# A change to a kernel

A Trainium2 kernel in raw Bass. Each change is traced through the code before it is run; then its result is given, and at the end why.

## The inputs

From the reference program:

~~~python
kernel_name = 'mk_xattn_seq_d2_seqx_r2_f9e0b3'
~~~

The reference program's inputs, by name, type and shape:

~~~text
x: float32 [64, 256, 512]
ctx_512: float32 [64, 256, 256]
L0_xattn_Wq: float32 [512, 512]
L0_xattn_bq: float32 [512]
L0_xattn_Wk: float32 [256, 512]
L0_xattn_bk: float32 [512]
L0_xattn_Wv: float32 [256, 512]
L0_xattn_bv: float32 [512]
L0_xattn_Wo: float32 [512, 512]
L0_xattn_bo: float32 [512]
L1_xattn_Wq: float32 [512, 512]
L1_xattn_bq: float32 [512]
L1_xattn_Wk: float32 [256, 512]
L1_xattn_bk: float32 [512]
L1_xattn_Wv: float32 [256, 512]
L1_xattn_bv: float32 [512]
L1_xattn_gamma: float32 [512]
L1_xattn_beta: float32 [512]
~~~

## The kernel

This version passes the check below. Parts that the changes do not touch are left out, as marked.

~~~python
import concourse.bass as bass
from concourse import mybir
from contextlib import ExitStack
P = 128
NSEQ, S, D, L = 64, 256, 512, 256
H = 512
PAIRS = NSEQ // 2
DT, LT, HT, ST = D // P, L // P, H // P, S // P
# ... lines 9 to 17 stand in the diff
SC_FRONT = ["S0a", "S0b"]
class Ring:
    def __init__(self, front, body):
        self.front, self.body = front, body
        self.last = [n for n in body if n not in front or n in ("G2", "G3")]
# ... lines 23 to 26 left out
    def number(self, name, i, last=False):
        if i is None:
            return self.index(name, i, last)
        return i * len(self.body) + (len(self.front) + self.index(name, i, last))
    def bank(self, name, i, last=False):
        return self.index(name, i, last) % 2
TP, PJ, SC, OT = (Ring(TP_FRONT, TP_BODY), Ring(PJ_FRONT, PJ_BODY), Ring(SC_FRONT, SC_BODY),
                  Ring([], OT_BODY))
def build(nc, x, ctxt, Wq0, bq0, Wk0, Wv0, bv0, Wo0, bo0, Wq1, Wk1, bk1, Wv1, bv1, gamma, beta, out):
# ... lines 36 to 38 left out
    c_v = ctxt.rearrange("(n s) (p q) d -> n p s (q d)", s=2, q=ST)
    o_v = out.rearrange("(n s) (p q) d -> n p s (q d)", s=2, q=ST)
    with ExitStack() as stack:
        def sb(name, shape, dt=f32):
            return stack.enter_context(nc.sbuf_tensor(name, shape, dt))
        def split(name, shape):
            return [sb(name + "_hi", shape, f32r), sb(name + "_lo", shape, f32r)]
        def sem(name):
            return stack.enter_context(nc.semaphore(name))
        ident = sb("ident", [P, P])
        A0 = split("A0", [P, DT, L])
# ... lines 50 to 57 stand in the diff
        bv1_b = sb("bv1_b", [P, D])
        gamma_b = sb("gamma_b", [P, D])
        beta_b = sb("beta_b", [P, D])
        bcol = sb("bcol", [P, 3, HT])
        half = sb("half", [P, 2 * ST])
        X = sb("X", [P, 2 * ST, D])
        R = [sb(f"R{n}", [P, 2 * ST, D]) for n in range(2)]
        Y = sb("Y", [P, 2 * ST, D])
        C = sb("C", [P, 2 * ST, L])
# ... lines 67 to 71 left out
        E0 = sb("E0", [P, 2 * ST, S])
        PT = split("PT", [P, 2, ST, S])
        PcT = split("PcT", [P, 2, LT, S])
        yT = split("yT", [P, 2, DT, S])
# ... lines 76 to 85 stand in the diff
        ve, rstd, nmu, nmr = (sb(n, [P, 4]) for n in ("ve", "rstd", "nmu", "nmr"))
        bank = [stack.enter_context(nc.psum_tensor(f"bank{n}", [P, 512], f32)) for n in range(8)]
        tp_bank, pj_bank, sc_bank, ot_bank = bank[0:2], bank[2:4], bank[4:6], bank[6:8]
        w_in = [sem(f"w_in{n}") for n in range(7)]
        b_in = sem("b_in")
        const_set = sem("const_set")
        su_full = sem("su_full")
        su_act, su_dve = sem("su_act"), sem("su_dve")
        x_in, c_in, y_out = sem("x_in"), sem("c_in"), sem("y_out")
        tp_full, tp_hi, tp_free = sem("tp_full"), sem("tp_hi"), sem("tp_free")
        pj_full, pj_hi, pj_free = sem("pj_full"), sem("pj_hi"), sem("pj_free")
        sc_full, sc_free = sem("sc_full"), sem("sc_free")
        ot_full, ot_free = sem("ot_full"), sem("ot_free")
        neg_max = sem("neg_max")
        rz1_set = sem("rz1_set")
# ... lines 101 to 108 stand in the diff
        Y_mul = sem("Y_mul")
# ... lines 110 to 122 stand in the diff
        block = stack.enter_context(nc.Block())
        def fp(ap):
            return ap.bitcast(f32)
        @block.sync
        def _(sp):
            def rows(a):
                return a.rearrange("(t p) n -> p t n", p=P)
            sp.dma_start(WqN, rows(Wq0)).then_inc(w_in[0], 16)
# ... lines 131 to 142 stand in the diff
                first = isinstance(n, int) and n == 1
                sp.wait_ge(tp_full, TP.number("cT1", None if first else n - 2) + 1)
                sp.wait_ge(Cs_set, n)
                sp.dma_start(C[:, :, :].rearrange("p (s q) l -> p s (q l)", s=2), c_v[n]).then_inc(c_in, 16)
                sp.wait_ge(R_set, n)
                sp.dma_start(X[:, :, :].rearrange("p (s q) d -> p s (q d)", s=2), x_v[n]).then_inc(x_in, 16)
            def store(i):
# ... lines 150 to 167 stand in the diff
                for n, s in enumerate(src):
                    last = nc.tensor.transpose(dst[:, n * P:(n + 1) * P], s, ident[:, :])
                return last
            pe.wait_ge(const_set, 2)
            pe.wait_ge(w_in[0], 16)
            for h in range(HT):
                transposes(bank[h], [WqN[:, d, h::HT] for d in range(DT)]).then_inc(su_full, 1)
            pe.wait_ge(w_in[1], 16)
            for h in range(0, HT, 2):
                transposes(bank[4 + h // 2], [WkN[:, l, k::HT] for k in (h, h + 1)
                                              for l in range(LT)]).then_inc(su_full, 1)
            pe.wait_ge(w_in[2], 16)
            for h in range(0, HT, 2):
                transposes(bank[6 + h // 2], [WvN[:, l, k::HT] for k in (h, h + 1)
                                              for l in range(LT)]).then_inc(su_full, 1)
            pe.wait_ge(su_act, 4)
            pe.wait_ge(su_dve, 3)
# ... lines 185 to 191 left out
            pe.wait_ge(b_in, 7 * 16)
# ... lines 193 to 208 left out
            pe.wait_ge(su_dve, 10)
            pe.wait_ge(w_in[4], 16)
            for h in range(HT):
                transposes(bank[h], [WqN[:, d, h::HT] for d in range(DT)]).then_inc(su_full, 1)
            pe.wait_ge(w_in[5], 16)
            for h in range(0, HT, 2):
                transposes(bank[4 + h // 2], [WkN[:, l, k::HT] for k in (h, h + 1)
                                              for l in range(LT)]).then_inc(su_full, 1)
            pe.wait_ge(su_act, 11)
            pe.wait_ge(su_dve, 12)
# ... lines 219 to 221 left out
                                            start=(h == 0), stop=(h == HT - 1))
            last.then_inc(su_full, 1)
            for d in range(DT):
                for h in range(HT):
# ... lines 226 to 232 stand in the diff
                    pe.wait_ge(free, k - 1)
            def tp(name, i, last, src):
                take(TP, name, i, last, tp_free)
                transposes(tp_bank[TP.bank(name, i, last)], src).then_inc(tp_full, 1)
            def tp_ready(name, i, last):
                pe.wait_ge(tp_free, TP.number(name, i, last) + 1)
            def pj_ready(name, i, last):
                pe.wait_ge(pj_free, PJ.number(name, i, last) + 1)
            def cT_(l, i):
                tp(f"cT{l}", i, False, [C[:, r, l * P:(l + 1) * P] for r in range(4)])
            def xT_(d, i):
                tp(f"xT{d}", i, False, [X[:, r, d * P:(d + 1) * P] for r in range(4)])
            def u_(l, i):
                take(PJ, f"u{l}", i, False, pj_free)
                product(pj_bank[PJ.bank(f"u{l}", i)][:, :], lambda a, t: A0[a][:, t, l * P:(l + 1) * P],
                        lambda b, t: xT[b][:, t, :], DT).then_inc(pj_full, 1)
            def G_(d, i, last):
                take(PJ, f"G{d}", i, last, pj_free)
                product(pj_bank[PJ.bank(f"G{d}", i, last)][:, :],
                        lambda a, t: A1T[a][:, t, d * P:(d + 1) * P],
                        lambda b, t: cT[b][:, t, :], LT).then_inc(pj_full, 1)
# ... lines 254 to 269 left out
            def Pc_(s, i, last, par):
                name = "P" + "ab"[s]
                tp_ready("PT" + "ab"[s], i, last)
                if s == 0:
                    pe.wait_ge(Cs_set, i + 1)
                take(PJ, name, i, last, pj_free)
                for l in range(LT):
                    done = product(pj_bank[PJ.bank(name, i, last)][:, l * S:(l + 1) * S],
                                   lambda a, t: Cs[par][a][:, 2 * s + t, l * P:(l + 1) * P],
                                   lambda b, t: PT[b][:, s, t, :], ST)
                done.then_inc(pj_full, 1)
            def out_(r, i, last):
                s, q = divmod(r, ST)
                if q == 0:
                    pj_ready("P" + "ab"[s], i, last)
                take(OT, f"out{r}", i, last, ot_free)
                product(ot_bank[OT.bank(f"out{r}", i)][:, :], lambda a, t: PcT[a][:, s, t, q * P:(q + 1) * P],
                        lambda b, t: Bv[b][:, t, :], LT).then_inc(ot_full, 1)
            def yT_(s, n, i, last):
                pe.wait_ge(ot_free, OT.number(f"out{2 * s + 1}", i, last) + 1)
                tp(f"yT{'ab'[s]}{n}", i, last, [R_(i, last)[:, 2 * s + q, d * P:(d + 1) * P]
                                                for d in (2 * n, 2 * n + 1) for q in range(ST)])
            def S1_(s, i, last):
# ... lines 293 to 297 left out
                for m in range(ST):
                    c = s * S + m * P
                    done = product(sc_bank[SC.bank(name, i, last)][:, m * S:(m + 1) * S],
                                   lambda a, t: G[a][:, t, c:c + P],
                                   lambda b, t: yT[b][:, s, t, :], DT)
                done.then_inc(sc_full, 1)
            def wc_(s, i, last, par):
                name = "w" + "ab"[s]
                pe.wait_ge(w_lo, 2 * i + (s + 1))
                take(PJ, name, i, last, pj_free)
                for l in range(LT):
                    done = product(pj_bank[PJ.bank(name, i, last)][:, l * S:(l + 1) * S],
                                   lambda a, t: Cs[par][a][:, 2 * s + t, l * P:(l + 1) * P],
                                   lambda b, t: w[b][:, s, t, :], ST)
# ... lines 312 to 332 stand in the diff
            pe.wait_ge(c_in, 16)
            cT_(0, None)
            cT_(1, None)
# ... lines 336 to 346 left out
            def body(i, par, last):
                R_now[0] = R[par]
                PT_(0, i, last)
# ... lines 350 to 398 stand in the diff
            body(1, 1, False)
            with pe.Fori(1, PAIRS // 2 - 1) as j:
                body(2 * j, 0, False)
                body(2 * j + 1, 1, False)
# ... lines 403 to 405 left out
        def _(act):
            def copy(dst, src, **kw):
                return nc.scalar.activation(dst, src, ACT.Copy, **kw)
            for n, v in enumerate((bq0, bv0, bk1)):
                act.dma_start(bcol[:, n, :], v.rearrange("(p t) -> p t", p=P)).then_inc(b_in, 16)
            for dst, v in ((c1_b, bo0), (bv1_b, bv1), (gamma_b, gamma), (beta_b, beta)):
                act.dma_start(dst[:, :], v.rearrange("(a n) -> a n", a=1).to_broadcast([P, D])
                              ).then_inc(b_in, 16)
            for h in range(HT):
                act.wait_ge(su_full, h + 1)
                copy(WqT[:, h, :], bank[h][:, :]).then_inc(su_act, 1)
            act.wait_ge(su_full, 10)
            for n in range(2):
                copy(A0[0][:, 2 * n:2 * n + 2, :], bank[n][:, :].rearrange("p (a b) -> p a b", a=2),
                     scale=SCALE).then_inc(su_act, 1)
            act.wait_ge(su_full, 12)
            copy(Bv[0][:, 0, :], bank[4][:, :])
            copy(Bv[0][:, 1, :], bank[5][:, :]).then_inc(su_act, 1)
            for h in range(HT):
                act.wait_ge(su_full, 14 + h)
                copy(WqT[:, h, :], bank[h][:, :]).then_inc(su_act, 1)
            act.wait_ge(w_in[6], 16)
            copy(V1[0][:, :, :], WvN).then_inc(su_act, 1)
# ... lines 429 to 438 stand in the diff
                src = pj_bank[PJ.bank(name, i, last)][:, :]
                if bias is None:
# ... lines 441 to 450 stand in the diff
                                                sc_bank[SC.bank(name, i, last)][:, q * S:(q + 1) * S],
                                                ACT.Exp, bias=nmax[:, r:r + 1], accum_out=Z[:, r:r + 1])
                done.then_inc(sc_free, 1)
            def w_(s, i):
                act.wait_ge(rz1_set, 2 * i + (s + 1))
                for m in range(ST):
                    r = 2 * s + m
# ... lines 458 to 473 stand in the diff
                    if not (isinstance(i, int) and i == 0):
                        act.wait_ge(y_out, 16 * i)
                nc.scalar.activation(Y[:, r, :], R[par][:, r, :], ACT.Identity, bias=nmr[:, r:r + 1],
                                     scale=rstd[:, r:r + 1]).then_inc(Y_set, 1)
            def context(i, par):
                act.wait_ge(c_in, 16 * i + 16)
                if not (isinstance(i, int) and i < 2):
                    act.wait_ge(pj_full, PJ.number("wb", i - 2) + 1)
                copy(Cs[par][0][:, :, :], C[:, :, :]).then_inc(Cs_hi, 1)
            def cT_(l, i):
                tp(f"cT{l}", i, False, cT[0][:, l, :])
            def xT_(d, i):
                tp(f"xT{d}", i, False, xT[0][:, d, :])
            def u_(l, i):
                pj(f"u{l}", i, False, uT[0][:, l, :], c0[:, l:l + 1])
            def G_(d, i, last):
# ... lines 490 to 497 stand in the diff
                xT_(d, None)
            u_(0, None)
# ... lines 500 to 549 stand in the diff
                body(2 * j, 0, False)
                body(2 * j + 1, 1, False)
            body(PAIRS - 2, 0, False)
            body(PAIRS - 1, 1, True)
            for r in range(4):
                normalise(r, PAIRS - 1, 1)
        @block.vector
        def _(dve):
# ... lines 558 to 563 stand in the diff
                nc.vector.tensor_copy(WkT[:, h:h + 2, :], bank[4 + h // 2][:, :].rearrange(
# ... lines 565 to 571 stand in the diff
                dve.wait_ge(su_full, 7 + h // 2)
                nc.vector.tensor_copy(WvT[:, h:h + 2, :], bank[6 + h // 2][:, :].rearrange(
                    "p (a b) -> p a b", a=2)).then_inc(su_dve, 1)
            for n in range(2):
                dve.wait_ge(su_act, 5 + n)
                nc.vector.scalar_tensor_tensor(
                    A0[1][:, 2 * n:2 * n + 2, :].rearrange("p a b -> p (a b)"), bank[n][:, :], SCALE,
                    fp(A0[0][:, 2 * n:2 * n + 2, :].rearrange("p a b -> p (a b)")),
                    ALU.mult, ALU.subtract).then_inc(su_dve, 1)
            dve.wait_ge(su_full, 11)
            nc.vector.tensor_scalar(c0[:, :], bank[2][:, 0:LT], SCALE, None, ALU.mult).then_inc(su_dve, 1)
            dve.wait_ge(su_act, 7)
            minus(Bv[1][:, 0, :], bank[4][:, :], Bv[0][:, 0, :])
            minus(Bv[1][:, 1, :], bank[5][:, :], Bv[0][:, 1, :]).then_inc(su_dve, 1)
            dve.wait_ge(su_full, 13)
            nc.vector.tensor_tensor(c1_b[:, :], bank[3][:, :], c1_b[:, :], ALU.add).then_inc(su_dve, 1)
            for h in range(0, HT, 2):
                dve.wait_ge(su_full, 18 + h // 2)
                nc.vector.tensor_copy(WkT[:, h:h + 2, :], bank[4 + h // 2][:, :].rearrange(
                    "p (a b) -> p a b", a=2)).then_inc(su_dve, 1)
            dve.wait_ge(su_act, 12)
            minus(V1[1][:, :, :], WvN, V1[0][:, :, :]).then_inc(su_dve, 1)
            for l in range(LT):
                dve.wait_ge(su_act, 13 + l)
                nc.vector.scalar_tensor_tensor(A1T[1][:, l, :], bank[6 + l][:, :], SCALE,
                                               fp(A1T[0][:, l, :]), ALU.mult, ALU.subtract
# ... lines 598 to 605 stand in the diff
            def pj(name, i, last, dst, hi, bias=None):
                dve.wait_ge(pj_hi, PJ.number(name, i, last) + 1)
                src = pj_bank[PJ.bank(name, i, last)][:, :]
                if bias is None:
                    minus(dst, src, hi).then_inc(pj_free, 1)
                else:
                    nc.vector.scalar_tensor_tensor(dst, src, bias, fp(hi), ALU.add, ALU.subtract
                                                   ).then_inc(pj_free, 1)
            def maxima(layer, s, i, last):
                name = f"S{layer}" + "ab"[s]
                dve.wait_ge(sc_full, SC.number(name, i, last) + 1)
                nmax = nmax0 if layer == 0 else nmax1
                nc.vector.tensor_reduce(nmax[:, 2 * s:2 * s + 2],
                                        sc_bank[SC.bank(name, i, last)][:, :].rearrange("p (a b) -> p a b", a=ST),
                                        AX.X, ALU.max, negate=True).then_inc(neg_max, 1)
            def cT_(l, i):
                tp(f"cT{l}", i, False, cT[1][:, l, :], cT[0][:, l, :])
            def xT_(d, i):
                tp(f"xT{d}", i, False, xT[1][:, d, :], xT[0][:, d, :])
            def u_(l, i):
                pj(f"u{l}", i, False, uT[1][:, l, :], uT[0][:, l, :], c0[:, l:l + 1])
            def G_(d, i, last):
# ... lines 628 to 633 stand in the diff
            def x1(r, i, last, par):
# ... lines 635 to 643 stand in the diff
                                               ).then_inc(ot_free, 1)
            def w_inv(s, i, last):
                dve.wait_ge(sc_free, SC.number("S1" + "ab"[s], i, last) + 1)
                nc.vector.reciprocal(rz1[:, 2 * s:2 * s + 2], Z1[:, 2 * s:2 * s + 2]).then_inc(rz1_set, 1)
            def w_(s, i):
                dve.wait_ge(w_hi, 2 * i + (s + 1))
                for m in range(ST):
                    r = 2 * s + m
                    done = nc.vector.scalar_tensor_tensor(w[1][:, s, m, :], E1[:, r, :], rz1[:, r:r + 1],
                                                          fp(w[0][:, s, m, :]), ALU.mult, ALU.subtract)
# ... lines 654 to 674 stand in the diff
                nc.vector.tensor_scalar(nmu[:, :], msum[:, :, 0], -0.5, None, ALU.mult).then_inc(mv_set, 1)
            for l in range(LT):
                cT_(l, None)
            for d in range(DT):
                xT_(d, None)
            u_(0, None)
            u_(1, None)
            G_(0, None, False)
# ... lines 683 to 736 stand in the diff
            pool.wait_ge(const_set, 1)
            nc.gpsimd.affine_select(out=ident[:, :], in_=ident[:, :], compare_op=ALU.not_equal, fill=1.0,
                                    base=0, pattern=[[-1, P]], channel_multiplier=1).then_inc(const_set, 1)
            def context(i, par):
                pool.wait_ge(Cs_hi, i + 1)
                nc.gpsimd.tensor_tensor(Cs[par][1][:, :, :], C[:, :, :], fp(Cs[par][0][:, :, :]),
                                        ALU.subtract).then_inc(Cs_set, 1)
            def residual(i, par, first=False):
                pool.wait_ge(tp_full, TP.number("xT3", None if first else i - 1) + 1)
                if not (isinstance(i, int) and i < 2):
                    pool.wait_ge(Y_set, 4 * i - 4)
# ... lines 748 to 758 stand in the diff
                pool.wait_ge(norm_step, i + 1)
                nc.gpsimd.tensor_tensor(nmr[:, :], nmu[:, :], rstd[:, :], ALU.mult).then_inc(norm_set, 1)
            def finish(i):
                for r in range(5):
                    if r < 4:
                        pool.wait_ge(Y_set, 4 * i + (r + 1))
                        nc.gpsimd.tensor_tensor(Y[:, r, :], Y[:, r, :], gamma_b[:, :], ALU.mult
                                                ).then_inc(Y_mul, 1)
                    if r > 0:
                        pool.wait_ge(Y_mul, 4 * i + r)
                        done = nc.gpsimd.tensor_tensor(Y[:, r - 1, :], Y[:, r - 1, :], beta_b[:, :], ALU.add)
                done.then_inc(Y_done, 1)
            def body(i, par, first=False):
# ... lines 772 to 782 stand in the diff
            with pool.Fori(1, PAIRS // 2 - 1) as j:
# ... lines 784 to 794 stand in the diff
def kernel(**inputs):
    import numpy as _np
    import concourse.bacc as _bacc
# ... lines 798 to 809 left out
~~~

## The check

Each version is built for the chip and then run in the instruction-level simulator with its race detector on. The run must end, and the outputs must be finite and agree with the reference within bounds. A version can fail by a data race, a semaphore race, a deadlock, NaN or inf, wrong values, a read of memory that it has not written, or a refusal by the build. The simulator fills memory that was never written with NaN and refuses most reads of bytes that still belong to an earlier tile. The race detector takes semaphore waits and drains, with what follows from them, as order. Queue order serves between TensorE's matmuls and transposes, except in the row-tile case below; on another engine it does not order a compute instruction's write after an earlier compute instruction's read, whatever the distance. It also counts as data races, when nothing orders them, two engines on one PSUM bank and 32-partition quadrant, reads included; two matmuls from different row tiles of one tiling mode into one bank and quadrant; and two Pool instructions in which different Q7 cores both read or both write the same 16 partitions, the cores being counted from each operand's start partition. A wait on an engine's compute instruction covers its earlier compute instructions. Most reads of SBUF or PSUM bytes last written under another tensor's name are refused, padding included.

## Change 1, to the kernel above

~~~diff
--- before.py
+++ after.py
@@ -9,9 +9,10 @@
 W = 2 * S
 SCALE = float(H) ** -0.5
 EPS = 1e-6
-TP_BODY = ["PTa", "PTb", "cT0", "cT1", "xT0", "xT1", "xT2", "xT3", "yTa0", "yTa1", "yTb0", "yTb1"]
+TP_BODY = ["PTa", "PTb", "cT0", "cT1", "xT0", "xT1", "xT2", "xT3", "yTa0", "yTa1", "yTb0", "yTb1",
+           "sa", "sb"]
 PJ_BODY = ["G2", "G3", "Pa", "Pb", "u0", "u1", "wa", "G0", "wb", "G1"]
-SC_BODY = ["S1a", "S1b", "S0a", "S0b", "sa", "sb"]
+SC_BODY = ["S1a", "S0a", "S1b", "S0b"]
 OT_BODY = ["out0", "out1", "out2", "out3", "pred0", "pred1", "pred2", "pred3"]
 TP_FRONT = ["cT0", "cT1", "xT0", "xT1", "xT2", "xT3"]
 PJ_FRONT = ["u0", "u1", "G0", "G1"]
@@ -50,8 +51,10 @@
         Bv = split("Bv", [P, LT, D])
         A1T = split("A1T", [P, LT, D])
         V1 = split("V1", [P, LT, D])
-        ones = sb("ones", [P, 2], f32r)
+        pick = sb("pick", [P, P], f32r)
+        pick_f = sb("pick_f", [P, P])
         ones_f = sb("ones_f", [P, P])
+        bvK = sb("bvK", [P, D], f32r)
         c0 = sb("c0", [P, LT])
         g1 = sb("g1", [P, DT])
         c1_b = sb("c1_b", [P, D])
@@ -76,10 +79,9 @@
         E1 = sb("E1", [P, 2 * ST, S])
         w = split("w", [P, 2, ST, S])
         wcT = split("wcT", [P, 2, LT, S])
-        sbv = sb("sbv", [P, 2, D])
+        srow = sb("srow", [P, 2, S], f32r)
         nmax0, Z0, rz0 = sb("nmax0", [P, 4]), sb("Z0", [P, 4]), sb("rz0", [P, 4])
         nmax1, Z1, rz1 = sb("nmax1", [P, 4]), sb("Z1", [P, 4]), sb("rz1", [P, 4])
-        s_sb = sb("s_sb", [P, 4])
         stats = sb("stats", [P, 4, 6])
         msum = sb("msum", [P, 4, 2])
         mdif, msq, vin = (sb(n, [P, 4]) for n in ("mdif", "msq", "vin"))
@@ -101,8 +103,6 @@
         w_hi, w_lo = sem("w_hi"), sem("w_lo")
         Cs_set = sem("Cs_set")
         R_set = sem("R_set")
-        sbv_set = sem("sbv_set")
-        R_sbv = sem("R_sbv")
         mv_set = sem("mv_set")
         norm_set = sem("norm_set")
         Y_set = sem("Y_set")
@@ -110,13 +110,14 @@
         Y_done = sem("Y_done")
         Cs_hi = sem("Cs_hi")
         norm_step = sem("norm_step")
-        dve_step = sem("dve_step")
+        rz0_set = sem("rz0_set")
+        ln_step = sem("ln_step")
         XS = X[:, :, :].rearrange("p a b -> p (a b)")
         WqN = R[0][:, :, :]
         WqT = R[1][:, :, :]
         WkN = E0[:, :, :].rearrange("p a b -> p (a b)").rearrange("p (t n) -> p t n", t=LT)
         WkT = E1[:, :, :]
-        WvN = sbv[:, :, :]
+        WvN = C[:, :, :].rearrange("p a b -> p (a b)").rearrange("p (t n) -> p t n", t=LT)
         WvT = XS[:, 0:HT * L].rearrange("p (t n) -> p t n", t=HT)
         WoN = Y[:, :, :]
         bvw = XS[:, HT * L:HT * L + HT * P].rearrange("p (t n) -> p t n", t=HT)
@@ -131,12 +132,13 @@
             sp.dma_start(WkN, rows(Wk0)).then_inc(w_in[1], 16)
             sp.dma_start(WvN, rows(Wv0)).then_inc(w_in[2], 16)
             sp.dma_start(WoN, Wo0.rearrange("(p t) n -> p t n", p=P)).then_inc(w_in[3], 16)
-            sp.dma_start(C[:, :, :].rearrange("p (s q) l -> p s (q l)", s=2), c_v[0]).then_inc(c_in, 16)
             sp.wait_ge(su_full, 6)
             sp.dma_start(WqN, rows(Wq1)).then_inc(w_in[4], 16)
             sp.dma_start(WkN, rows(Wk1)).then_inc(w_in[5], 16)
             sp.wait_ge(su_full, 8)
             sp.dma_start(WvN, rows(Wv1)).then_inc(w_in[6], 16)
+            sp.wait_ge(su_dve, 13)
+            sp.dma_start(C[:, :, :].rearrange("p (s q) l -> p s (q l)", s=2), c_v[0]).then_inc(c_in, 16)
             sp.wait_ge(su_full, 13)
             sp.dma_start(X[:, :, :].rearrange("p (s q) d -> p s (q d)", s=2), x_v[0]).then_inc(x_in, 16)
             def load(n):
@@ -150,18 +152,19 @@
                 sp.wait_ge(Y_done, i + 1)
                 sp.dma_start(o_v[i], Y[:, :, :].rearrange("p (s q) d -> p s (q d)", s=2)).then_inc(y_out, 16)
             load(1)
-            with sp.Fori(2, PAIRS) as n:
+            load(2)
+            with sp.Fori(3, PAIRS) as n:
                 load(n)
-                store(n - 2)
-            store(PAIRS - 2)
-            store(PAIRS - 1)
+                store(n - 3)
+            for n in range(PAIRS - 3, PAIRS):
+                store(n)
             sp.wait_ge(y_out, 16 * PAIRS)
         @block.tensor
         def _(pe):
-            def product(dst, stat, mov, k):
+            def product(dst, stat, mov, k, first=True):
                 for t in range(k):
                     for n, (a, b) in enumerate(((0, 0), (0, 1), (1, 0))):
-                        last = nc.tensor.matmul(dst, stat(a, t), mov(b, t), start=(t == 0 and n == 0),
+                        last = nc.tensor.matmul(dst, stat(a, t), mov(b, t), start=(first and t == 0 and n == 0),
                                                 stop=(t == k - 1 and n == 2))
                 return last
             def transposes(dst, src):
@@ -226,7 +229,7 @@
                     last = nc.tensor.matmul(bank[5][:, d:d + 1], WqT[:, h, d * P:(d + 1) * P],
                                             bcol[:, 2, h:h + 1], start=(h == 0), stop=(h == HT - 1))
             last.then_inc(su_full, 1)
-            pe.wait_ge(su_dve, 16)
+            pe.wait_ge(su_dve, 17)
             def take(ring, name, i, last, free):
                 k = ring.number(name, i, last)
                 if not (isinstance(k, int) and k < 2):
@@ -312,21 +315,23 @@
                 done.then_inc(pj_full, 1)
             def s_(s, i, last):
                 name = "s" + "ab"[s]
-                take(SC, name, i, last, sc_free)
-                for q in range(ST):
-                    for t in range(ST):
-                        for a in range(2):
-                            done = nc.tensor.matmul(sc_bank[SC.bank(name, i, last)][:, 2 * q:2 * q + 2],
-                                                    w[a][:, s, t, q * P:(q + 1) * P], ones[:, :],
-                                                    start=(t == 0 and a == 0), stop=(t == ST - 1 and a == 1))
-                done.then_inc(sc_full, 1)
+                take(TP, name, i, last, tp_free)
+                dst = tp_bank[TP.bank(name, i, last)][:, 0:S]
+                for t in range(ST):
+                    for b in range(2):
+                        done = nc.tensor.matmul(dst, pick[:, :], w[b][:, s, t, :], start=(t == 0 and b == 0),
+                                                stop=(t == ST - 1 and b == 1))
+                done.then_inc(tp_full, 1)
             def pred_(r, i, last):
                 s, q = divmod(r, ST)
                 if q == 0:
                     pj_ready("w" + "ab"[s], i, last)
+                    tp_ready("s" + "ab"[s], i, last)
                 take(OT, f"pred{r}", i, last, ot_free)
-                product(ot_bank[OT.bank(f"pred{r}", i)][:, :], lambda a, t: wcT[a][:, s, t, q * P:(q + 1) * P],
-                        lambda b, t: V1[b][:, t, :], LT).then_inc(ot_full, 1)
+                dst = ot_bank[OT.bank(f"pred{r}", i)][:, :]
+                nc.tensor.matmul(dst, srow[:, s, q * P:(q + 1) * P], bvK[:, :], start=True, stop=False)
+                product(dst, lambda a, t: wcT[a][:, s, t, q * P:(q + 1) * P],
+                        lambda b, t: V1[b][:, t, :], LT, first=False).then_inc(ot_full, 1)
             R_now = [None]
             def R_(i, last):
                 return R_now[0]
@@ -350,49 +355,42 @@
                 G_(2, i, last)
                 PT_(1, i, last)
                 G_(3, i, last)
-                Pc_(0, i, last, par)
                 if not last:
                     pe.wait_ge(c_in, 16 * i + 32)
                     cT_(0, i)
+                Pc_(0, i, last, par)
+                if not last:
+                    cT_(1, i)
                 Pc_(1, i, last, par)
                 if not last:
-                    cT_(1, i)
-                out_(0, i, last)
-                if not last:
                     pe.wait_ge(x_in, 16 * i + 32)
-                    xT_(0, i)
-                out_(1, i, last)
-                if not last:
-                    xT_(1, i)
-                out_(2, i, last)
-                if not last:
-                    xT_(2, i)
-                out_(3, i, last)
-                if not last:
-                    xT_(3, i)
+                for r in range(4):
+                    if not last:
+                        xT_(r, i)
+                    out_(r, i, last)
                 yT_(0, 0, i, last)
                 if not last:
                     tp_ready("xT3", i, last)
                     u_(0, i)
                 yT_(0, 1, i, last)
+                if not last:
+                    u_(1, i)
                 yT_(1, 0, i, last)
-                if not last:
-                    u_(1, i)
+                S1_(0, i, last)
                 yT_(1, 1, i, last)
-                S1_(0, i, last)
-                S1_(1, i, last)
                 if not last:
                     pj_ready("u1", i, last)
                     S0_(0, i)
+                S1_(1, i, last)
+                wc_(0, i, last, par)
+                if not last:
                     S0_(1, i)
-                wc_(0, i, last, par)
-                if not last:
                     G_(0, i, last)
                 s_(0, i, last)
                 wc_(1, i, last, par)
+                s_(1, i, last)
                 if not last:
                     G_(1, i, last)
-                s_(1, i, last)
                 for r in range(4):
                     pred_(r, i, last)
             body(0, 0, False)
@@ -429,10 +427,10 @@
             act.wait_ge(su_full, 20)
             for l in range(LT):
                 copy(A1T[0][:, l, :], bank[6 + l][:, :], scale=SCALE).then_inc(su_act, 1)
-            def tp(name, i, last, dst):
+            def tp(name, i, last, dst, cols=slice(0, 512)):
                 k = TP.number(name, i, last)
                 act.wait_ge(tp_full, k + 1)
-                copy(dst, tp_bank[TP.bank(name, i, last)][:, :]).then_inc(tp_hi, 1)
+                copy(dst, tp_bank[TP.bank(name, i, last)][:, cols]).then_inc(tp_hi, 1)
             def pj(name, i, last, dst, bias=None):
                 k = PJ.number(name, i, last)
                 act.wait_ge(pj_full, k + 1)
@@ -441,10 +439,10 @@
                     copy(dst, src).then_inc(pj_hi, 1)
                 else:
                     nc.scalar.activation(dst, src, ACT.Identity, bias=bias).then_inc(pj_hi, 1)
-            def exps(layer, s, i, last, count):
+            def exps(layer, s, i, last):
                 name = f"S{layer}" + "ab"[s]
                 E, Z, nmax = (E0, Z0, nmax0) if layer == 0 else (E1, Z1, nmax1)
-                act.wait_ge(neg_max, count)
+                act.wait_ge(neg_max, SC.number(name, i, last) + 1)
                 for q in range(ST):
                     r = 2 * s + q
                     done = nc.scalar.activation(E[:, r, :],
@@ -458,16 +456,7 @@
                     done = copy(w[0][:, s, m, :], E1[:, r, :], scale=rz1[:, r:r + 1])
                 done.then_inc(w_hi, 1)
             def s_(s, i, last):
-                name = "s" + "ab"[s]
-                act.wait_ge(sc_full, SC.number(name, i, last) + 1)
-                copy(s_sb[:, 2 * s:2 * s + 2], sc_bank[SC.bank(name, i, last)][:, 0:2 * ST:2]
-                     ).then_inc(sc_free, 1)
-                act.wait_ge(sc_free, SC.number(name, i, last) + 1)
-                for q in range(ST):
-                    r = 2 * s + q
-                    if not (isinstance(i, int) and i == 0 and r < 2):
-                        act.wait_ge(R_sbv, 4 * i + (r - 1))
-                    copy(sbv[:, q, :], bv1_b[:, :], scale=s_sb[:, r:r + 1]).then_inc(sbv_set, 1)
+                tp("s" + "ab"[s], i, last, srow[:, s, :], slice(0, S))
             def normalise(r, i, par):
                 if r == 0:
                     act.wait_ge(norm_set, i + 1)
@@ -490,8 +479,15 @@
                 pj(f"G{d}", i, last, G[0][:, d, :], g1[:, d:d + 1])
             def flat(t, s):
                 return t[:, s, :, :].rearrange("p a b -> p (a b)")
+            def yT_(s, n, i, last):
+                tp(f"yT{'ab'[s]}{n}", i, last, yT[0][:, s, 2 * n:2 * n + 2, :].rearrange("p a b -> p (a b)"))
+            act.wait_ge(b_in, 7 * 16)
+            for r in (0, 32):
+                copy(bvK[r:r + 1, :], bv1_b[r:r + 1, :])
+            copy(w[0][64:65, :, :, :].rearrange("p a b c -> p (a b c)")[:, 0:D], bv1_b[64:65, :]
+                 ).then_inc(su_act, 1)
             context(0, 0)
-            act.wait_ge(su_dve, 16)
+            act.wait_ge(su_dve, 17)
             for l in range(LT):
                 cT_(l, None)
             for d in range(DT):
@@ -500,50 +496,52 @@
             u_(1, None)
             G_(0, None, False)
             G_(1, None, False)
-            exps(0, 0, None, False, 1)
-            exps(0, 1, None, False, 2)
+            exps(0, 0, None, False)
+            exps(0, 1, None, False)
             def body(i, par, last, first=False):
-                nm = 4 * i + 2
                 tp("PTa", i, last, flat(PT[0], 0))
                 G_(2, i, last)
                 tp("PTb", i, last, flat(PT[0], 1))
-                if not last:
+                G_(3, i, last)
+                if not last:
+                    cT_(0, i)
+                pj("Pa", i, last, flat(PcT[0], 0))
+                if not last:
+                    cT_(1, i)
                     context(i + 1, 1 - par)
-                G_(3, i, last)
-                pj("Pa", i, last, flat(PcT[0], 0))
-                if not last:
-                    cT_(0, i)
                 pj("Pb", i, last, flat(PcT[0], 1))
                 if not last:
-                    cT_(1, i)
-                for r in range(4):
-                    if not last:
-                        xT_(r, i)
-                    if not first:
-                        normalise(r, i - 1, 1 - par)
-                tp("yTa0", i, last, yT[0][:, 0, 0:2, :].rearrange("p a b -> p (a b)"))
+                    for d in range(DT):
+                        xT_(d, i)
+                yT_(0, 0, i, last)
                 if not last:
                     u_(0, i)
-                tp("yTa1", i, last, yT[0][:, 0, 2:4, :].rearrange("p a b -> p (a b)"))
-                tp("yTb0", i, last, yT[0][:, 1, 0:2, :].rearrange("p a b -> p (a b)"))
+                yT_(0, 1, i, last)
+                if not first:
+                    normalise(0, i - 1, 1 - par)
+                    normalise(1, i - 1, 1 - par)
                 if not last:
                     u_(1, i)
-                tp("yTb1", i, last, yT[0][:, 1, 2:4, :].rearrange("p a b -> p (a b)"))
-                exps(1, 0, i, last, nm + 1)
+                yT_(1, 0, i, last)
+                if not first:
+                    normalise(2, i - 1, 1 - par)
+                    normalise(3, i - 1, 1 - par)
+                yT_(1, 1, i, last)
+                exps(1, 0, i, last)
                 w_(0, i)
-                exps(1, 1, i, last, nm + 2)
+                if not last:
+                    exps(0, 0, i, last)
+                exps(1, 1, i, last)
                 w_(1, i)
-                if not last:
-                    exps(0, 0, i, last, nm + 3)
                 pj("wa", i, last, flat(wcT[0], 0))
                 if not last:
-                    exps(0, 1, i, last, nm + 4)
+                    exps(0, 1, i, last)
                     G_(0, i, last)
                 s_(0, i, last)
                 pj("wb", i, last, flat(wcT[0], 1))
+                s_(1, i, last)
                 if not last:
                     G_(1, i, last)
-                s_(1, i, last)
             body(0, 0, False, True)
             body(1, 1, False)
             with act.Fori(1, PAIRS // 2 - 1) as j:
@@ -558,6 +556,8 @@
             def minus(dst, src, hi):
                 return nc.vector.tensor_tensor(dst, src, fp(hi), ALU.subtract)
             nc.vector.memset(half[:, :], -0.5)
+            nc.vector.memset(pick_f[:, :], 0.0)
+            nc.vector.memset(bvK[:, :], 0.0)
             nc.vector.memset(ones_f[:, :], 1.0).then_inc(su_dve, 1)
             for h in range(0, HT, 2):
                 dve.wait_ge(su_full, 5 + h // 2)
@@ -565,7 +565,9 @@
                     "p (a b) -> p a b", a=2)).then_inc(su_dve, 1)
             dve.wait_ge(b_in, 7 * 16)
             dve.wait_ge(su_dve, 1)
-            nc.vector.tensor_copy(ones[:, :], ones_f[:, 0:2])
+            nc.vector.tensor_copy(pick[:, :], pick_f[:, :])
+            for c in (0, 32, 64):
+                nc.vector.tensor_copy(pick[:, c:c + 1], ones_f[:, 0:1])
             for h in range(HT):
                 nc.vector.tensor_scalar(bvw[:, h, :], ones_f[:, :], bcol[:, 1, h:h + 1], None, ALU.mult)
             for h in range(0, HT, 2):
@@ -598,8 +600,11 @@
                                                ).then_inc(su_dve, 1)
             dve.wait_ge(su_full, 21)
             nc.vector.tensor_scalar(g1[:, :], bank[5][:, 0:DT], SCALE, None, ALU.mult).then_inc(su_dve, 1)
-            dve.wait_ge(su_dve, 16)
-            steps = [0]
+            dve.wait_ge(su_act, 15)
+            nc.vector.tensor_tensor(bvK[64:65, :], bv1_b[64:65, :],
+                                    fp(w[0][64:65, :, :, :].rearrange("p a b c -> p (a b c)")[:, 0:D]),
+                                    ALU.subtract).then_inc(su_dve, 1)
+            dve.wait_ge(su_dve, 17)
             def tp(name, i, last, dst, hi):
                 dve.wait_ge(tp_hi, TP.number(name, i, last) + 1)
                 minus(dst, tp_bank[TP.bank(name, i, last)][:, :], hi).then_inc(tp_free, 1)
@@ -628,6 +633,11 @@
                 pj(f"G{d}", i, last, G[1][:, d, :], G[0][:, d, :], g1[:, d:d + 1])
             def flat(t, s):
                 return t[:, s, :, :].rearrange("p a b -> p (a b)")
+            def s_(s, i, last):
+                name = "s" + "ab"[s]
+                dve.wait_ge(tp_hi, TP.number(name, i, last) + 1)
+                minus(srow[32:33, s, :], tp_bank[TP.bank(name, i, last)][32:33, 0:S], srow[32:33, s, :]
+                      ).then_inc(tp_free, 1)
             def yT_(s, n, i, last):
                 tp(f"yT{'ab'[s]}{n}", i, last, *[yT[a][:, s, 2 * n:2 * n + 2, :].rearrange(
                     "p a b -> p (a b)") for a in (1, 0)])
@@ -635,9 +645,9 @@
                 if r == 0:
                     sums = SC.number("S0b", None) if isinstance(i, int) and i == 0 else SC.number("S0b", i - 1)
                     dve.wait_ge(sc_free, sums + 1)
-                    nc.vector.reciprocal(rz0[:, :], Z0[:, :]).then_inc(dve_step, 1)
+                    nc.vector.reciprocal(rz0[:, :], Z0[:, :]).then_inc(rz0_set, 1)
                     dve.wait_ge(R_set, i + 1)
-                    dve.wait_ge(dve_step, 7 * i + 1)
+                    dve.wait_ge(rz0_set, i + 1)
                 dve.wait_ge(ot_full, OT.number(f"out{r}", i, last) + 1)
                 nc.vector.scalar_tensor_tensor(R[par][:, r, :], ot_bank[OT.bank(f"out{r}", i)][:, :],
                                                rz0[:, r:r + 1], R[par][:, r, :], ALU.mult, ALU.add
@@ -654,21 +664,22 @@
                 done.then_inc(w_lo, 1)
             def x2(r, i, last, par):
                 dve.wait_ge(ot_full, OT.number(f"pred{r}", i, last) + 1)
-                dve.wait_ge(R_sbv, 4 * i + (r + 1))
                 nc.vector.tensor_tensor(R[par][:, r, :], ot_bank[OT.bank(f"pred{r}", i)][:, :],
                                         R[par][:, r, :], ALU.add).then_inc(ot_free, 1)
-                dve.wait_ge(ot_free, OT.number(f"pred{r}", i, last) + 1)
-                nc.vector.bn_stats(stats[:, r, :], R[par][:, r, :]).then_inc(dve_step, 1)
+            def statistics(r, i, par):
+                if r == 0:
+                    dve.wait_ge(ot_free, 8 * i + 8)
+                nc.vector.bn_stats(stats[:, r, :], R[par][:, r, :]).then_inc(ln_step, 1)
             def variances(i):
-                dve.wait_ge(dve_step, 7 * i + 5)
+                dve.wait_ge(ln_step, 6 * i + 4)
                 nc.vector.tensor_tensor(msum[:, :, :], stats[:, :, 1:3], stats[:, :, 4:6], ALU.add)
                 nc.vector.tensor_tensor(mdif[:, :], stats[:, :, 1], stats[:, :, 4], ALU.subtract
-                                        ).then_inc(dve_step, 1)
-                dve.wait_ge(dve_step, 7 * i + 6)
+                                        ).then_inc(ln_step, 1)
+                dve.wait_ge(ln_step, 6 * i + 5)
                 nc.vector.scalar_tensor_tensor(msq[:, :], mdif[:, :], 0.25, mdif[:, :], ALU.mult, ALU.mult)
                 nc.vector.tensor_scalar(vin[:, :], msum[:, :, 1], 1.0 / D, EPS, ALU.mult, ALU.add
-                                        ).then_inc(dve_step, 1)
-                dve.wait_ge(dve_step, 7 * i + 7)
+                                        ).then_inc(ln_step, 1)
+                dve.wait_ge(ln_step, 6 * i + 6)
                 if not (isinstance(i, int) and i == 0):
                     dve.wait_ge(norm_set, i)
                 nc.vector.tensor_tensor(ve[:, :], vin[:, :], msq[:, :], ALU.add)
@@ -683,54 +694,62 @@
             G_(1, None, False)
             maxima(0, 0, None, False)
             maxima(0, 1, None, False)
-            def body(i, par, last):
+            def body(i, par, last, first=False):
                 tp("PTa", i, last, flat(PT[1], 0), flat(PT[0], 0))
                 G_(2, i, last)
                 tp("PTb", i, last, flat(PT[1], 1), flat(PT[0], 1))
                 G_(3, i, last)
+                if not last:
+                    cT_(0, i)
                 pj("Pa", i, last, flat(PcT[1], 0), flat(PcT[0], 0))
                 if not last:
-                    cT_(0, i)
+                    cT_(1, i)
                 pj("Pb", i, last, flat(PcT[1], 1), flat(PcT[0], 1))
-                if not last:
-                    cT_(1, i)
                 for r in range(4):
-                    x1(r, i, last, par)
+                    if not first:
+                        statistics(r, i - 1, 1 - par)
                     if not last:
                         xT_(r, i)
+                    x1(r, i, last, par)
                 yT_(0, 0, i, last)
+                if not first:
+                    variances(i - 1)
                 if not last:
                     u_(0, i)
                 yT_(0, 1, i, last)
+                if not last:
+                    u_(1, i)
                 yT_(1, 0, i, last)
-                if not last:
-                    u_(1, i)
+                maxima(1, 0, i, last)
                 yT_(1, 1, i, last)
-                maxima(1, 0, i, last)
+                if not last:
+                    maxima(0, 0, i, last)
                 w_inv(0, i, last)
                 w_(0, i)
                 maxima(1, 1, i, last)
                 w_inv(1, i, last)
                 w_(1, i)
-                if not last:
-                    maxima(0, 0, i, last)
+                pj("wa", i, last, flat(wcT[1], 0), flat(wcT[0], 0))
+                if not last:
                     maxima(0, 1, i, last)
-                pj("wa", i, last, flat(wcT[1], 0), flat(wcT[0], 0))
-                if not last:
                     G_(0, i, last)
+                s_(0, i, last)
                 pj("wb", i, last, flat(wcT[1], 1), flat(wcT[0], 1))
+                s_(1, i, last)
                 if not last:
                     G_(1, i, last)
                 for r in range(4):
                     x2(r, i, last, par)
-                variances(i)
-            body(0, 0, False)
+            body(0, 0, False, True)
             body(1, 1, False)
             with dve.Fori(1, PAIRS // 2 - 1) as j:
                 body(2 * j, 0, False)
                 body(2 * j + 1, 1, False)
             body(PAIRS - 2, 0, False)
             body(PAIRS - 1, 1, True)
+            for r in range(4):
+                statistics(r, PAIRS - 1, 1)
+            variances(PAIRS - 1)
         @block.gpsimd
         def _(pool):
             nc.gpsimd.memset(ident[:, :], 0.0).then_inc(const_set, 1)
@@ -748,11 +767,6 @@
                 for r in range(4):
                     done = nc.gpsimd.tensor_tensor(R[par][:, r, :], X[:, r, :], c1_b[:, :], ALU.add)
                 done.then_inc(R_set, 1)
-            def add_sbv(i, par):
-                for r in range(4):
-                    pool.wait_ge(sbv_set, 4 * i + (r + 1))
-                    nc.gpsimd.tensor_tensor(R[par][:, r, :], R[par][:, r, :], sbv[:, r % 2, :], ALU.add
-                                            ).then_inc(R_sbv, 1)
             def scales(i):
                 pool.wait_ge(mv_set, i + 1)
                 nc.gpsimd.tensor_tensor(rstd[:, :], ve[:, :], half[:, :], ALU.pow).then_inc(norm_step, 1)
@@ -772,11 +786,11 @@
                 context(i + 1, 1 - par)
                 if not first:
                     scales(i - 1)
+                residual(i + 1, 1 - par)
+                if not first:
                     finish(i - 1)
-                residual(i + 1, 1 - par)
-                add_sbv(i, par)
             context(0, 0)
-            pool.wait_ge(su_dve, 16)
+            pool.wait_ge(su_dve, 10)
             residual(0, 0, True)
             body(0, 0, True)
             body(1, 1)
@@ -784,11 +798,9 @@
                 body(2 * j, 0)
                 body(2 * j + 1, 1)
             body(PAIRS - 2, 0)
-            scales(PAIRS - 2)
-            finish(PAIRS - 2)
-            add_sbv(PAIRS - 1, 1)
-            scales(PAIRS - 1)
-            finish(PAIRS - 1)
+            for i in (PAIRS - 2, PAIRS - 1):
+                scales(i)
+                finish(i)
 _INS = ["x", "ctx_512", "L0_xattn_Wq", "L0_xattn_bq", "L0_xattn_Wk", "L0_xattn_Wv", "L0_xattn_bv",
         "L0_xattn_Wo", "L0_xattn_bo", "L1_xattn_Wq", "L1_xattn_Wk", "L1_xattn_bk", "L1_xattn_Wv",
         "L1_xattn_bv", "L1_xattn_gamma", "L1_xattn_beta"]
~~~

### Trace

1. Hunks in order.
- Rings: `sa`, `sb` move from SC to TP (14 names); SC becomes S1a, S0a, S1b, S0b.
- Buffers: `pick`, `pick_f`, `bvK` and `srow` arrive; `ones`, `sbv` and `s_sb` leave; `WvN` now lies in C.
- Semaphores: `sbv_set`, `R_sbv` and `dve_step` go; `rz0_set` and `ln_step` come.
- SP: the C load for pair 0 waits su_dve 13; stores lag loads by three.
- PE: s is a row product into a TP bank; pred opens with a bias matmul; the body is reordered.
- ACT: `exps` counts by SC number, s goes through `tp`, bvK rows are written, the body is reordered.
- DVE: new memsets and pick copies, the bvK low row, `s_`, and `statistics` delayed by one body.
- Pool: `add_sbv` goes, the su_dve wait falls to 10, and residual precedes finish.

2. Setup counts. su_dve: ones_f 1, WkT 2-3, WvT 4-5, A0 6-7, c0 8, Bv 9, c1_b 10, WkT 11-12, V1 13, A1T 14-15, g1 16, bvK 17. su_act: 4, A0 6, Bv 7, WqT 11, V1 12, A1T 14, new 15. The waits at 17, 15, 13 and 10 name the intended items. C is loaded at su_dve 13, after DVE's last WvN read; ACT's read is covered by su_act 12. That closes.

3. Ring order. PE, ACT and DVE all walk TP as PTa, PTb, cT0, cT1, xT0-3, yTa0, yTa1, yTb0, yTb1, sa, sb, and PJ as G2, G3, Pa, Pb, u0, u1, wa, G0, wb, G1. TP numbers are 14i + 6 + index and SC numbers 4i + 2 + index. Front and body lengths are even, so parity holds. In SC, S0a(0) is number 3 and waits sc_free 2, the front pair. neg_max rises once per maxima in that order: S1a(0) gives 3, and `exps` waits 2 + 1 = 3. At i = 31 only S1a and S1b remain, at 126 and 127.

4. Does the SC interleave lock? PE's S1b needs S1a freed by ACT, which needs only DVE's first maxima. DVE then blocks on S0a, which PE issues after u1 is ready; DVE passed u1 earlier. PE's S0b needs S0a freed, and ACT's `exps(0, 0)` comes after `w_(0)`, whose rz1 is set after `maxima(0, 0)`. No cycle appears.

5. Do late stores lock? In ACT body i, `normalise(0, i - 1)` waits y_out 16(i-1), so store(i-2), issued after load(i+1). That load needs R_set i+1, from residual(i) in Pool body i-1, which waits Y_set 4i-4 from ACT body i-1. For i = 2: load(3), R_set 3, Y_set 4, all before ACT body 2. At the end, store(30) needs finish(30), before normalise(31). It closes.

6. Statistics. `dve.wait_ge(ot_free, 8 * i + 8)` for pair 0 is 8: all out and pred adds. Later x1 increments come after this wait. ln_step goes 6i+4, +5, +6, six per pair; for i = 31 the last wait is 192. R[1-par] is rewritten by residual only after Y_set, which follows the statistics through mv_set and norm_set. x2 lost R_sbv, but x1's write is ordered by ot_free, which PE waits before yT, and DVE waits tp_hi from those transposes. It closes.

7. Bias arithmetic. pick has ones in columns 0, 32 and 64, so those three output partitions hold the key sums and the rest hold 0. ACT writes the high part in every srow row; DVE makes row 32 the low part. bvK rows 0 and 32 are high, row 64 low. The product is high·high + low·high + high·low. The bias matmul has `start=True` over all 512 columns and the rest run with `first=False`, so they accumulate as the Trainium skill's PSUM page states. pred waits `tp_ready` on sa and sb. DVE reads the TP bank after tp_hi, so ACT is out of it.

8. Space. Named large tensors, with Cs, cT, xT, uT and G at their used shapes, give 201,728 bytes; pick, pick_f, bvK and srow add 5,120; small ones about 430. That is about 207,300 against about 212,800. It fits.

9. First writers. bvK is zeroed by DVE before su_dve 1. ACT writes rows 0 and 32 after su_full 20, which PE reached past su_dve 12, so the memset is ordered. DVE's row 64 write waits su_act 15, whose chain includes the memset. The scratch in w[0] partition 64 is written by ACT, read by DVE, and rewritten after su_dve 17. The memset takes an f32r output directly, while pick is copied from pick_f; the Trainium skill does not say whether that is refused.

10. The pick writes. After `dve.wait_ge(su_dve, 1)` come `nc.vector.tensor_copy(pick[:, :], pick_f[:, :])` and then, for c = 0, 32, 64, `nc.vector.tensor_copy(pick[:, c:c + 1], ones_f[:, 0:1])`. The first covers bytes 0-511 of each partition and the second bytes 0-3, 128-131 and 256-259. Does anything order these overlapping writes? The first carries no increment, and no wait or drain lies between. The earlier su_dve 1 covers only the memsets. The check takes waits and drains as order and grants queue order only to TensorE. The Trainium skill's VectorE page says the automatic DRAIN is no data-visibility fence. PE's later wait on 17 orders its read after both writes, not the writes against each other.

11. Contrast with neighbours: ident's memset and affine_select on Pool have a const_set wait between them, and the two DVE writers of bvK are linked through su_act 15. The pick pair has nothing similar.

12. Weighing. The body, counts, stores and arithmetic close. The overlapping DVE writes to pick stand open on every schedule and are met in setup. The f32r memset is a lesser doubt about the build. The forecast is a data race on pick, with some chance that same-engine write-after-write is tolerated.

Verdict before the run: it fails with a data race (chance of passing: 42 in 100).

### Result

The version was refused by the build.

~~~text
AssertionError: memset: ap has dtype dt.float32r, which MEMSET cannot write (the compiler back end fails NEFF generation with NCC_IXCG864, an ISA check); memset a float32 bitcast of the access pattern instead, ap.bitcast(dt.float32), which fills it with the constant's float32 bits (a float32r matmul truncates the low 12 mantissa bits of whatever the tile holds)
  line 819, in kernel: build(nc, *args)
  line 554, in build: @block.vector
  line 560, in _: nc.vector.memset(bvK[:, :], 0.0)
~~~

## Trying a fix

Step 9 names the spot and leaves its refusal open. MEMSET cannot write `dt.float32r`, and the added `nc.vector.memset(bvK[:, :], 0.0)`, line 560, passes `bvK` in that dtype. The repair needs a float32 view of the same zeros; `fp` supplies it. The other printed memsets write float32 tensors.

~~~diff
--- before.py
+++ after.py
@@ -558,5 +558,5 @@
             nc.vector.memset(half[:, :], -0.5)
             nc.vector.memset(pick_f[:, :], 0.0)
-            nc.vector.memset(bvK[:, :], 0.0)
+            nc.vector.memset(fp(bvK[:, :]), 0.0)
             nc.vector.memset(ones_f[:, :], 1.0).then_inc(su_dve, 1)
             for h in range(0, HT, 2):
~~~

The helper `fp` gives the float32 view that the message asks for. Zero bits lose nothing in a float32r matmul, and no count or byte of space moves. The refusal stopped the build early, so later faults may be hidden. The main one is step 10's pair of overlapping DVE writes to `pick`; the check's text rules out queue order for a write after a read but is less plain on a write after a write. A pass is somewhat likelier than not. Chance of passing: 63 in 100.

The patched version failed with a data race.

~~~text
RaceCondition: Single-core race (core 0)
WRITE(pick) without proper synchronization with prior op WRITE(pick) which is DVE instruction #7, but this WRITE is only synchronized with DVE instructions through #4.
Prior Instruction I-3135 : DVE TensorCopy wait:S[su_dve]>=1 out=[dt.float32r@pick_set:[[128, 128], [1, 128]]] in=[dt.float32@pick_f_set:[[128, 128], [1, 128]]] 
Current Instruction I-3136 : DVE TensorCopy out=[dt.float32r@pick_set:[[128, 128], [1, 1]]] in=[dt.float32@ones_f_set:[[128, 128], [1, 1]]] 
~~~

### A second try, on top of the first

The first cause was right and its patch held: the build passes, and the fault of step 10 now shows. DVE instructions #1 to #4 are the four memsets, #5 and #6 the first `WkT` copies, and #7 (I-3135) the added whole copy into `pick`. The wait `su_dve` 1 reaches only #4. I-3136 then rewrites column 0, and the loop later rewrites columns 32 and 64, with no wait in between; queue order on DVE does not serve. Either a counted wait or disjoint destinations would do. Disjoint ones are chosen, since an added `su_dve` increment would shift every later count up to 17. Among the other new buffers, `bvK` and the `w[0]` scratch are linked by `su_act` 15 and `su_dve` 17, and `srow` by `tp_hi` and `tp_free`.

~~~diff
--- before.py
+++ after.py
@@ -566,7 +566,7 @@
             dve.wait_ge(b_in, 7 * 16)
             dve.wait_ge(su_dve, 1)
-            nc.vector.tensor_copy(pick[:, :], pick_f[:, :])
-            for c in (0, 32, 64):
+            for c, e in ((0, 32), (32, 64), (64, P)):
                 nc.vector.tensor_copy(pick[:, c:c + 1], ones_f[:, 0:1])
+                nc.vector.tensor_copy(pick[:, c + 1:e], pick_f[:, c + 1:e])
             for h in range(HT):
                 nc.vector.tensor_scalar(bvw[:, h, :], ones_f[:, :], bcol[:, 1, h:h + 1], None, ALU.mult)
~~~

The six copies cover columns 0 to 127 once each, so no two writes meet and `pick` is complete before the matmuls that wait for `su_dve` 17. Both sources were set under the `su_dve` 1 wait, and no count or space changes. What remains is a fault that this race hid, in the reordered bodies or the row product; steps 3 to 7 hold on a recount of the printed lines, so a pass is likely. Chance of passing: 85 in 100.

The patched version passed the check.

The pass confirms both patches together: the float32 view ended the refusal, and the disjoint copies ended the race on `pick`. The run before it had tested the first patch alone, and there the refusal was already gone; the second patch was run only on top of the first. The patched version was not run on a chip. The patch cures the fault for the check, with no wait or increment added. It gives up no part of the change, at the price of six copies where four stood. The printed code shows no other place to mend.

## Why change 1 failed

The first rule is the builder's: an output of MEMSET may not have dtype float32r. It is enforced while the kernel is traced, before any simulation, so the race could not show in that run. Before the change `half` and `ones_f` were memset as float32, and the float32r `ones` was filled by a copy of `ones_f`.

The second rule is the race detector's: two DVE writes to the same bytes need a wait or drain that orders them. Queue order does not serve, even for neighbouring instructions. The old `ones` had a single writer among the printed lines, so it needed no such order.

On a chip. The build refuses this version, so no program exists and nothing reaches a chip.

The trace in hindsight. Step 12 went wrong in weight. Step 9 saw that "The memset takes an f32r output directly, while pick is copied from pick_f" and left open whether that is refused; step 12 called it a lesser doubt and forecast the data race as the outcome. The printed code gave a clue: the old kernel made its float32r `ones` with `nc.vector.tensor_copy(ones[:, :], ones_f[:, 0:2])` after a memset of `ones_f`, and the change repeats that detour for `pick` but not for `bvK`. A build refusal also precedes any simulated race, so it ranks first.

Step 10 holds: once the refusal was gone, the second run reported the overlap on `pick` as a data race. The verdict named a real fault, but not the one that ended the first run. The patched version lacks it, since its copies into `pick` cover disjoint columns.

Step 8's total of about 207,300 bytes rests on shapes that are not all printed. What can be recounted is growth of 5,120 bytes against 4,120 removed (`ones`, `sbv`, `s_sb`), a net 1,000.

To carry over. When a change adds a float32r tensor, check the dtype of each instruction's output against what that instruction may write, MEMSET above all. A constant that the passing code reaches by a float32 memset and a copy is a sign that the direct memset may be refused. Then check that two writes of one engine other than TensorE to the same bytes are ordered by a wait or a drain, directly or through other engines, or make them disjoint.
